# A change to a kernel

A Trainium2 kernel in raw Bass. Each change is traced through the code before it is run; then its result is given, and at the end why.

## The inputs

The reference program's inputs, by name, type and shape:

~~~text
x: float32 [4, 256, 64, 64]
L0_conv_weight: float32 [256, 256, 3, 3]
L0_conv_bias: float32 [256]
L0_conv_offset_w: float32 [18, 256, 3, 3]
L0_conv_offset_b: float32 [18]
L0_ffn_router_w: float32 [8, 256]
L0_ffn_w1: float32 [8, 256, 256]
L0_ffn_b1: float32 [8, 256]
L0_ffn_w2: float32 [8, 256, 256]
L0_ffn_b2: float32 [8, 256]
~~~

## The kernel

This version passes the check below. Parts that the changes do not touch are left out, as marked.

~~~python
import concourse.bass as bass
from concourse import mybir
from contextlib import ExitStack
B, C, HH, WW = 4, 256, 64, 64
NE, F = 8, 256
KK = 9
P = 128
CC = C // P
TOK = 512
TILES = TOK // P
ROWS = TOK // WW
GPI = HH * WW // TOK
G = B * GPI
TAPS = TILES * KK
PAIRS = TAPS // 2
HALF = TAPS // 2
SLOTS = KK
TY, TX, ENTRY = HH + 1, WW + 2, 2 * C
PY, PX = HH + 2, WW + 2
OC = 2 * KK
WI = HALF * 5
LAST_PAIR = [(KK * j + KK - 1) // 2 for j in range(TILES)]
C_BASE, C_ROW, C_IMG, C_IOTA, C_ID, C_SEL, C_PART, C_END = 0, 72, 104, 136, 144, 272, 326, 328
OM = 3 * 2 * OC
HR = ROWS // 2
A_L1 = 5
A_SOFT = A_L1 + 3
A_STAT = 1
A_L2 = A_L1 + 3
A_INIT = 8
A_COMBT = 12
LOW_PE = [0, 2, 8, 9, 10]
LOW_DVE = [m for m in range(PAIRS) if m not in LOW_PE]
A_FIN = A_L2 + 16
N_BIAS, N_BIAS_0 = SLOTS + 5, SLOTS + 17
A_OPEN = G + 2
M_HIGH, M_LOW = (4, 8), (6, 10)
def build(nc, x, conv_w, conv_b, off_w, off_b, router_w, w1, b1, w2, b2, const, out):
    f32, f32r, i32, u32 = mybir.dt.float32, mybir.dt.float32r, mybir.dt.int32, mybir.dt.uint32
    ALU, ACT, AX = mybir.AluOpType, mybir.ActivationFunctionType, mybir.AxisListType
    ds = bass.ds
    table = nc.dram_tensor("table", (B, TY, TX, 2, C), f32, kind="Internal").ap()
    table_flat = table.rearrange("b y x h (c o) -> (b y x h c) o", o=1)
    resid = nc.dram_tensor("resid", (G, P, TILES * C), f32, kind="Internal").ap()
    sets = nc.dram_tensor("sets", (G, 2, P, WI), f32, kind="Internal").ap()
    ctx = ExitStack()
    with ctx:
        def sb(name, shape, dt=f32):
            return ctx.enter_context(nc.sbuf_tensor(name, shape, dt))
        def sem(name):
            return ctx.enter_context(nc.semaphore(name))
        big = sb("big", [P, 2 * CC * PY * PX], f32r)
        NPAD = CC * PY * PX
        img_hi = big[:, 0:NPAD].rearrange("p (k y x) -> p k y x", k=CC, y=PY)
        img_lo = big[:, NPAD:2 * NPAD].rearrange("p (k y x) -> p k y x", k=CC, y=PY)
        NW = NE * 2 * 256
# ... lines 57 to 59 left out
        ow = sb("ow", [P, 3, CC, 3, 2, OC], f32r)
        rw = sb("rw", [P, CC, 2 * NE], f32r)
        work = sb("work", [P, SLOTS, 4 * C])
        xin = [work[:, q:q + 1, :].rearrange("p s (k n) -> p (s k) n", k=CC) for q in (0, 1)]
        def tok4(s):
            return work[:, s:s + 1, :].rearrange("p s (j c) -> p (s j) c", j=TILES)
        xtok, xnorm = [tok4(2), tok4(3)], [tok4(4), tok4(5)]
        samp = sb("samp", [P, 2, 2, C])
        sT_hi = sb("sT_hi", [P, 2, 2, CC, P], f32r)
        sT_lo = sb("sT_lo", [P, 2, 2, CC, P], f32r)
        set_sb = [sb("set_a", [P, WI]), sb("set_b", [P, WI])]
        moe = sb("moe", [P, 5, 1024])
# ... lines 72 to 76 left out
        hfull = moe[:, 4:5, :].rearrange("p s (u n) -> p (s u) n", u=2)
        stage_w = moe[:, :, :].rearrange("p s n -> p (s n)")
        stage_e = moe[:, 1:5, :].rearrange("p s n -> p (s n)")
        xres = sb("xres", [P, TILES, C])
        tnT_hi = sb("tnT_hi", [P, CC, TOK], f32r)
        tnT_lo = sb("tnT_lo", [P, CC, TOK], f32r)
        h_hi = sb("h_hi", [P, 2, 2, TOK], f32r)
# ... lines 84 to 90 left out
        cbias, b2_sb = cbias_sb[:, :], cbias_sb[0:3 * NE, :]
        small = sb("small", [P, 380])
        def sm(a, n):
            return small[:, a:a + n]
        stats = sm(0, 24).rearrange("p (j s) -> p j s", j=TILES)
# ... lines 96 to 104 left out
        b2_hi = big[0:3 * NE, 4 * NW + TOK:4 * NW + TOK + C]
        b2_parts = big[0:3 * NE, 4 * NW + TOK + C:4 * NW + TOK + 2 * C]
        comb24 = cst[:, 0:TILES * 3 * NE].rearrange("p (j e) -> p j e", j=TILES)
        spare = xres[:, :, :].rearrange("p j c -> p (j c)")
        _, pos, flr, gt, clp, w_hi1, w_lo0 = [spare[:, 72 * n:72 * (n + 1)] for n in range(7)]
        flr_i = spare[:, 504:576].bitcast(i32)
        t36 = spare[:, 576:612]
        set_out = spare[:, 612:612 + 2 * WI].rearrange("p (s n) -> p s n", s=2)
        samp_flat = samp[:, :, :, :].rearrange("p a q c -> p (a q c)")
        zero_sb = samp_flat[:, C:C + ENTRY]
        sel = cst[0:OM, C_SEL:C_PART].rearrange("p (x o) -> p x o", x=3)
        ps = ctx.enter_context(nc.psum_tensor("ps", [P, 8, 512], f32))
# ... lines 117 to 120 left out
        a_t1 = sem("a_t1"); a_xt = sem("a_xt"); a_ve = sem("a_ve"); a_std = sem("a_std"); a_nb = sem("a_nb"); a_xn = sem("a_xn")
        a_t2 = sem("a_t2"); a_hi = sem("a_hi"); a_lo = sem("a_lo")
        a_oc = sem("a_oc"); a_os = sem("a_os"); a_ot = sem("a_ot"); a_off = sem("a_off"); a_pos = sem("a_pos"); a_set = sem("a_set")
        s_tab = [sem("s_tab0"), sem("s_tab1")]; s_res = [sem("s_res0"), sem("s_res1")]; s_set = sem("s_set")
        s_stage = sem("s_stage"); s_ehi = sem("s_ehi"); s_elo = sem("s_elo")
        s_setl = [sem("s_setl_a"), sem("s_setl_b")]
        s_gath = [sem(f"s_gath{n}") for n in range(SLOTS)]
        s_mul = sem("s_mul"); s_acc = sem("s_acc"); s_sT = sem("s_sT"); s_shi = sem("s_shi"); s_slo = sem("s_slo")
        s_neg = sem("s_neg"); s_slp = sem("s_slp"); s_stat = sem("s_stat"); s_ident = sem("s_ident")
        s_conv = sem("s_conv"); s_ev = sem("s_ev"); s_xr = sem("s_xr"); s_xb = sem("s_xb"); s_cb = sem("s_cb")
        s_ve = sem("s_ve"); s_std = sem("s_std"); s_nb = sem("s_nb"); s_tn = sem("s_tn"); s_tnT = sem("s_tnT")
        s_tnhi = sem("s_tnhi"); s_tnneg = sem("s_tnneg"); s_tnlo = sem("s_tnlo")
        s_rt = sem("s_rt"); s_lm = sem("s_lm"); s_ex = sem("s_ex"); s_comb = sem("s_comb")
# ... lines 134 to 139 left out
        def after(e, s, v):
            if not isinstance(v, int) or v > 0:
                e.wait_ge(s, v)
        def wait_apart(e, s, v):
            e.wait_ge(s, v)
            if not isinstance(v, int):
                e.sem_inc(s_apart[e.engine], 1)
        def wait_low(e, i, m):
            if m < 0:
                i, m = i - 1, m + PAIRS
            of, s = (LOW_PE, s_slp) if m in LOW_PE else (LOW_DVE, s_slo)
            e.wait_ge(s, len(of) * i + of.index(m) + 1)
        class Chain:
            def __init__(self, e, s, start):
                self.e, self.s, self.start, self.n = e, s, start, 0
            def __call__(self, ins):
                self.n += 1
                ins.then_inc(self.s, 1)
            def wait(self, wait=None):
                (wait or type(self.e).wait_ge)(self.e, self.s, self.start + self.n)
        def splits():
            n_conv, n_off = KK * CC * C, KK * CC * OC
            def raw(a, n, w):
                return stage_w[:, a:a + n].rearrange("p (k n) -> p k n", n=w)
            def part(t, lo, w):
                return t[:, :, lo * w:(lo + 1) * w]
# ... lines 166 to 171 left out
        N_LAG, H_LAG, O_LAG, T_LAG, A_LAG = 1, 2, 4, 5, 6
        A_PEEL = A_LAG + 2
        A_STEPS = G + A_LAG
        ZEROS = 10
        def on(i, lag):
            return not isinstance(i, int) or lag <= i < G + lag
        @block.sync
        def _(sp):
            def load_x(i, q):
                b, g = i // GPI, i % GPI
                src = x.rearrange("b (k p) n -> b p k n", p=P)[ds(b, 1), :, :, ds(g * TOK, TOK)]
                sp.dma_start(xin[q], src.rearrange("a p k n -> (a p) k n")).then_inc(s_xin[q], 16)
# ... lines 184 to 186 left out
            NC_, NO_ = KK * CC * C, KK * CC * OC
# ... lines 188 to 195 left out
            for b in range(B):
                sp.dma_start(table[b, :, 0, :, :].rearrange("y h c -> y (h c)"), zero_sb[0:TY, :]).then_inc(s_tabz, 16)
                sp.dma_start(table[b, :, TX - 1, :, :].rearrange("y h c -> y (h c)"), zero_sb[0:TY, :]).then_inc(s_tabz, 16)
                sp.dma_start(table[b, 0, 1:1 + WW, 0, :], zero_sb[0:WW, 0:C]).then_inc(s_tabz, 16)
                sp.dma_start(table[b, TY - 1, 1:1 + WW, 1, :], zero_sb[0:WW, 0:C]).then_inc(s_tabz, 16)
            def phase_a(i, q, has_load=True):
                if has_load:
                    sp.wait_ge(a_t1, i + 1)
                    load_x(i + 2, q)
                if on(i, 0):
                    sp.wait_ge(a_xt, i + 1)
                    sp.dma_start(resid[ds(i, 1), :, :].rearrange("a p n -> (a p) n"),
                                 xtok[q].rearrange("p j c -> p (j c)")).then_inc(s_res[q], 16)
                if on(i, N_LAG):
                    o = i - N_LAG
                    b, g = o // GPI, o % GPI
                    sp.wait_ge(a_xn, o + 1)
                    for r in range(2):
                        for h in range(2):
                            row = g * ROWS + r + 1 - h
                            dst = table[ds(b, 1), ds(row, TILES, 2), 1:1 + WW, h, :]
                            sp.dma_start(dst.rearrange("a j x c -> x (a j) c"),
                                         xnorm[1 - q][r * WW:(r + 1) * WW, :, :]).then_inc(s_tab[1 - q], 16)
                if on(i, A_LAG):
                    sp.wait_ge(a_set, i - A_LAG + 1)
                    sp.dma_start(sets[ds(i - A_LAG, 1), :, :, :].rearrange("a s p n -> p (a s) n"),
                                 set_out).then_inc(s_set, 16)
            for i in range(A_PEEL):
                phase_a(i, i % 2)
            sp.wait_ge(s_cwhi, 5)
            sp.wait_ge(s_cwlo, 5)
            sp.dma_start(stage_e, w1).then_inc(s_stage, 16)
            with sp.Fori(A_PEEL // 2, G // 2 - 1) as two:
                for q in range(2):
                    phase_a(2 * two + q, q)
            def load_set(i, h):
                sp.dma_start(set_sb[h][:, :], sets[ds(i, 1), h, :, :].rearrange("a p n -> (a p) n")).then_inc(s_setl[h], 16)
            def load_resid(i):
                sp.dma_start(xres[:, :, :].rearrange("p j c -> p (j c)"),
                             resid[ds(i, 1), :, :].rearrange("a p n -> (a p) n")).then_inc(s_xr, 16)
            def store(i, c):
                b, g = i // GPI, i % GPI
                sp.wait_ge(s_fin, 2 * i + c + 1)
                dst = out[ds(b, 1), c * P:(c + 1) * P, ds(g * TOK, TOK)]
                sp.dma_start(dst.rearrange("a p n -> (a p) n"), ostage[:, c, :]).then_inc(s_out[c], 16)
            for i in range(G - 2, A_STEPS):
                phase_a(i, i % 2, False)
                if i == G:
                    sp.wait_ge(s_set, 16 * (G - A_LAG + 1))
                    load_set(0, 0)
                    load_set(0, 1)
            sp.wait_ge(s_set, 16 * G)
            for q in range(2):
                sp.wait_ge(s_res[q], 16 * (G // 2))
            load_resid(0)
            sp.wait_ge(s_b2, 1)
            sp.dma_start(cbias, bass.AP(conv_b.tensor, 0, [[0, P], [1, C]])).then_inc(s_cb, 16)
            sp.wait_ge(s_ehi, 1)
            sp.wait_ge(s_elo, 1)
            sp.dma_start(stage_e, w2).then_inc(s_stage, 16)
            def phase_b(i, samp_, prev, tail, next_):
                if samp_ and prev:
                    sp.wait_ge(s_acc, 6 * PAIRS * i)
                    load_set(i, 1)
                    sp.wait_ge(s_ev, 2 * i)
                    load_resid(i)
                if tail:
                    for c in range(CC):
                        store(i - 2, c)
                if next_:
                    sp.wait_ge(s_acc, 6 * (PAIRS * i + PAIRS // 2))
                    load_set(i + 1, 0)
            phase_b(0, True, False, False, True)
            phase_b(1, True, True, False, True)
            with sp.Fori(2, G - 1) as i:
                phase_b(i, True, True, True, True)
# ... lines 272 to 277 left out
        def _(pool):
            pool.memset(zero_sb, 0.0).then_inc(s_zero, 1)
            pool.memset(obias[:, :], 0.0).then_inc(s_zero, 1)
            for img in (img_hi, img_lo):
                for edge in (img[:, :, 0, :], img[:, :, PY - 1, :], img[:, :, 1:PY - 1, 0],
                             img[:, :, 1:PY - 1, PX - 1]):
                    pool.memset(edge.bitcast(f32), 0.0).then_inc(s_zero, 1)
            pool.wait_ge(s_tabz, 16 * 4 * B)
            for q in range(2):
                pool.wait_ge(s_tab[q], 16 * 4 * (G // 2))
                pool.wait_ge(s_res[q], 16 * (G // 2))
            pool.wait_ge(a_t2, G)
            def add_bias(i):
                pool.wait_ge(s_xr, 16 * (i + 1))
                pool.tensor_tensor(xres[:, :, :], xres[:, :, :],
                                   cbias.rearrange("p (a c) -> p a c", a=1).broadcast_to([P, TILES, C]),
                                   ALU.add).then_inc(s_xb, 1)
            def gathers(i, first):
                for n in range(TAPS):
                    if n == (N_BIAS_0 if first else N_BIAS):
                        if first:
                            pool.wait_ge(s_cb, 16)
                        add_bias(i)
                    if not first or n >= SLOTS:
                        wait_apart(pool, s_acc, 6 * (PAIRS * i + (n - SLOTS) // 2 + 1))
                    if n % HALF == 0:
                        wait_apart(pool, s_setl[n // HALF], 16 * (i + 1))
                    at = 4 * HALF + n % HALF
                    pool.indirect_dma_start(
                        out=work[:, n % SLOTS, :], out_offset=None, in_=table_flat,
                        in_offset=bass.IndirectOffsetOnAxis(
                            ap=set_sb[n // HALF][:, at:at + 1].bitcast(u32), axis=0),
                    ).then_inc(s_gath[n % SLOTS], 16)
            gathers(0, True)
            with pool.Fori(1, G) as i:
                gathers(i, False)
        @block.scalar
        def _(act):
            def weights_high(n):
                raw, hi, _ = splits()[n]
                act.activation(hi, raw, ACT.Copy).then_inc(s_cwhi, 1)
            act.wait_ge(s_const, 16)
            act.activation(neg[:, :], ident, ACT.Copy, scale=-1.0).then_inc(s_ident, 1)
            def phase_a(i, q):
                if on(i, 0):
                    act.wait_ge(a_t1, i + 1)
                    if not isinstance(i, int) or i >= 2:
                        act.wait_ge(s_res[q], 8 * (i - q))
                    act.activation(xtok[q], ps[:, 0:2, :].rearrange("p b (j c) -> p (b j) c", c=C), ACT.Copy).then_inc(a_xt, 1)
                if on(i, H_LAG):
                    o = i - H_LAG
                    act.wait_ge(a_t2, o + 1)
                    row = 1 + (o % GPI) * ROWS
                    for k in range(CC):
                        ins = act.activation(img_hi[:, k, ds(row, ROWS), 1:1 + WW],
                                             bank(2 + k).rearrange("p (r x) -> p r x", r=ROWS), ACT.Copy)
                    ins.then_inc(a_hi, 1)
                if on(i, N_LAG):
                    o = i - N_LAG
                    act.wait_ge(a_nb, o + 1)
                    if not isinstance(i, int) or o >= 2:
                        act.wait_ge(s_tab[1 - q], 32 * (o - (1 - q)))
                        act.wait_ge(a_t2, o - 1)
                    for j in range(TILES):
                        ins = act.activation(xnorm[1 - q][:, j, :], xtok[1 - q][:, j, :], ACT.Identity,
                                             bias=shift[:, j:j + 1], scale=rstd[:, j:j + 1])
                    ins.then_inc(a_xn, 1)
                if on(i, 0):
                    act.wait_ge(a_ve, i + 1)
                    act.activation(std, var_eps, ACT.Sqrt).then_inc(a_std, 1)
                if on(i, O_LAG):
                    o = i - O_LAG
                    act.wait_ge(a_oc, o + 1)
                    if isinstance(i, int) and o == 0:
                        act.wait_ge(s_cwlo, 3)
                    if not isinstance(i, int) or o >= 1:
                        act.wait_ge(a_ot, o)
                    act.activation(offs_sb.rearrange("p (h r) x -> p h (r x)", h=2), ps[0:OM, 4:6, 0:HR * PX],
                                   ACT.Identity, bias=obias[:, 0:1]).then_inc(a_os, 1)
# ... lines 357 to 372 left out
            def experts_high(n):
                act.wait_ge(s_stage, 16 * (n + 1))
                act.activation((w1h, w2h)[n].rearrange("p e k n -> p (e k n)"), stage_e, ACT.Copy).then_inc(s_ehi, 1)
            def first_corner(i, m, first):
                for q in range(2):
                    n = 2 * m + q
                    h, at = n // HALF, 4 * (n % HALF)
                    if q == 0 and m % (PAIRS // 2) == 0:
                        act.wait_ge(s_setl[h], 16 * (i + 1))
                    act.wait_ge(s_gath[n % SLOTS], 16 * (TILES * i + n // SLOTS + 1))
                    if q == 0 and not (first and m < 2):
                        act.wait_ge(s_sT, PAIRS * i + m - 1)
                    ins = act.activation(samp[:, m % 2, q, :], work[:, n % SLOTS, 0:C], ACT.Copy,
                                         scale=set_sb[h][:, at:at + 1])
                ins.then_inc(s_mul, 1)
            def samples_low(i, m):
                act.wait_ge(s_neg, len(LOW_PE) * i + LOW_PE.index(m) + 1)
                act.activation(sT_lo[:, m % 2, :, :, :].rearrange("p q k n -> p (q k n)"),
                               bank(m % 2), ACT.Copy).then_inc(s_slp, 1)
            def short_steps(g, a):
                if a == A_STAT + 1:
                    act.wait_ge(s_ve, g + 1)
                    act.activation(std, var_eps, ACT.Sqrt).then_inc(s_std, 1)
                if a == A_STAT + 4:
                    act.wait_ge(s_tnneg, g + 1)
                    act.activation(tnT_lo[:, :, :], ps[:, 4:6, :], ACT.Copy).then_inc(s_tnlo, 1)
                if a == A_SOFT - 1:
                    act.wait_ge(s_lm, g + 1)
                    act.activation(ex, lm, ACT.Exp).then_inc(s_ex, 1)
# ... lines 402 to 440 left out
            def phase_b(i, samp_, prev, tail, next_, first=False):
                for m in range(PAIRS):
                    if samp_:
                        if m + 1 < PAIRS:
                            first_corner(i, m + 1, first)
                        elif next_:
                            first_corner(i + 1, 0, False)
                    if samp_ and m - 1 in LOW_PE:
                        samples_low(i, m - 1)
                    elif prev and m == 0 and PAIRS - 1 in LOW_PE:
                        samples_low(i - 1, PAIRS - 1)
                    if prev:
                        short_steps(i - 1, m)
                    if samp_:
                        act.wait_ge(s_sT, PAIRS * i + m + 1)
                        if not (first and m < 2):
                            act.wait_ge(s_conv, PAIRS * i + m - 1)
                        act.activation(sT_hi[:, m % 2, :, :, :].rearrange("p q k n -> p (q k n)"),
                                       bank(m % 2), ACT.Copy).then_inc(s_shi, 1)
                    if first and A_OPEN + m < G + O_LAG:
                        phase_a(A_OPEN + m, (A_OPEN + m) % 2)
                    if first and m in M_HIGH:
                        experts_high(M_HIGH.index(m))
                    if first and m == M_HIGH[0]:
                        act.activation(b2_hi, b2_sb, ACT.Copy).then_inc(s_b2hi, 1)
                    if tail:
                        experts(i - 2, m + PAIRS)
                    if prev:
                        experts(i - 1, m)
# ... lines 470 to 479 left out
        def _(dve):
            def weights_low(n):
                raw, hi, lo = splits()[n]
                dve.wait_ge(s_cwhi, n + 1)
                dve.tensor_tensor(lo, raw, hi.bitcast(f32), ALU.subtract).then_inc(s_cwlo, 1)
            dve.wait_ge(s_const, 16)
            def pairs_of(t):
                v = t.rearrange("p (n s) -> p n s", s=2)
                return v[:, :, 0], v[:, :, 1]
            NA_IDX = 16
# ... lines 490 to 498 left out
                def two(t):
                    return t.rearrange("p (s n) -> p s n", s=2)
# ... lines 501 to 535 left out
            def phase_a(i, q):
                ch = Chain(dve, v_c, T1N * min(i, G) if isinstance(i, int) else T1N * i)
                ix = Chain(dve, v_a, NA_IDX * (i - A_LAG) if on(i, A_LAG) else 0)
                for r in range(1, 13):
                    if on(i, A_LAG) and r < 12:
                        coords(i - A_LAG, ix, r)
                    if on(i, 0):
                        if r == 2:
                            dve.wait_ge(a_xt, i + 1)
                        if r in (2, 3, 6, 7):
                            j = (2, 3, 6, 7).index(r)
                            ch(dve.bn_stats(stats[:, j, :], xtok[q][:, j, :]))
                        if r == 8:
                            ch.wait(wait_apart)
                            for j in range(TILES):
                                ch(dve.bn_aggr(mv[:, j, :], stats[:, j, :]))
                        if r == 9:
                            ch.wait()
                            dve.tensor_scalar(var_eps, mv[:, :, 1], 1e-6, None, ALU.add).then_inc(a_ve, 1)
                        if r == 11:
                            dve.wait_ge(a_std, i + 1)
                            ch(dve.reciprocal(rstd, std))
                        if r == 12:
                            ch.wait()
                            dve.scalar_tensor_tensor(shift, mv[:, :, 0], -1.0, rstd, ALU.mult, ALU.mult).then_inc(a_nb, 1)
                    if on(i, H_LAG) and r in (4, 5):
                        o, k = i - H_LAG, r - 4
                        dve.wait_ge(a_hi, o + 1)
                        row = 1 + (o % GPI) * ROWS
                        ins = dve.tensor_tensor(img_lo[:, k, ds(row, ROWS), 1:1 + WW],
                                                bank(2 + k).rearrange("p (r x) -> p r x", r=ROWS),
                                                img_hi[:, k, ds(row, ROWS), 1:1 + WW].bitcast(f32), ALU.subtract)
                        if k == CC - 1:
                            ins.then_inc(a_lo, 1)
                assert (ch.n, ix.n) == (T1N * on(i, 0), NA_IDX * on(i, A_LAG))
# ... lines 571 to 580 left out
            def experts_low(n):
                dve.wait_ge(s_ehi, n + 1)
                dve.tensor_tensor((w1l, w2l)[n].rearrange("p e k n -> p (e k n)"), stage_e,
                                  (w1h, w2h)[n].rearrange("p e k n -> p (e k n)").bitcast(f32),
                                  ALU.subtract).then_inc(s_elo, 1)
# ... lines 586 to 594 left out
            def corner(i, m, c):
                done = 6 * (PAIRS * i + m)
                if c == 1:
                    dve.wait_ge(s_mul, PAIRS * i + m + 1)
                for q in range(2):
                    n = 2 * m + q
                    at = 4 * (n % HALF) + c
                    if c > 1:
                        dve.wait_ge(s_acc, done + 2 * (c - 2) + q + 1)
                    dve.scalar_tensor_tensor(samp[:, m % 2, q, :], work[:, n % SLOTS, c * C:(c + 1) * C],
                                             set_sb[n // HALF][:, at:at + 1], samp[:, m % 2, q, :],
                                             ALU.mult, ALU.add).then_inc(s_acc, 1)
            def samples_low(i, m):
                dve.wait_ge(s_shi, PAIRS * i + m + 1)
                dve.tensor_tensor(sT_lo[:, m % 2, :, :, :].rearrange("p q k n -> p (q k n)"), bank(m % 2),
                                  sT_hi[:, m % 2, :, :, :].rearrange("p q k n -> p (q k n)").bitcast(f32),
                                  ALU.subtract).then_inc(s_slo, 1)
            def evacuate(i, h):
                dve.wait_ge(s_conv, PAIRS * i + LAST_PAIR[2 * h + 1] + 1)
                if h == 0:
                    dve.wait_ge(s_xb, i + 1)
                    after(dve, s_init, 2 * i)
                dve.tensor_tensor(x1[:, 2 * h:2 * h + 2, :], bank(2 + h).rearrange("p (j c) -> p j c", c=C),
                                  xres[:, 2 * h:2 * h + 2, :], ALU.add).then_inc(s_ev, 1)
            def statistics(i, h):
                dve.wait_ge(s_ev, 2 * i + h + 1)
                for j in (2 * h, 2 * h + 1):
                    dve.bn_stats(stats[:, j, :], x1[:, j, :]).then_inc(s_stat, 1)
# ... lines 623 to 627 left out
            def add_expert(g, s):
                e_, half = s // 2, s % 2
                dve.wait_ge(s_l2, 16 * g + s + 1)
                if s < 2:
                    dve.wait_ge(s_init, 2 * g + s + 1)
                    dve.wait_ge(s_comb, g + 1)
                for jj in range(2):
                    j = 2 * half + jj
                    ins = dve.scalar_tensor_tensor(acc[:, j, :], ps[:, 6, jj * C:(jj + 1) * C], comb[:, j, e_:e_ + 1],
                                                   acc[:, j, :], ALU.mult, ALU.add)
                ins.then_inc(s_y2d, 1)
            NB_STEP = 29
            def bc(t):
                return t.rearrange("p (j a) -> p j a", a=1).broadcast_to([P, TILES, NE])
# ... lines 642 to 723 left out
            def phase_b(i, samp_, prev, tail, first=False):
                g = i - 1
                if prev:
                    ch = Chain(dve, v_b, NB_STEP * g)
                def late(a):
                    return [(n, b) for n, b, on in ((i - 2, a + PAIRS, tail), (g, a, prev)) if on]
                for m in range(PAIRS):
                    for c in (1, 2, 3):
                        if samp_:
                            corner(i, m, c)
                        if prev:
                            short_steps(g, m, c, ch)
                    if samp_ and m - 1 in LOW_DVE:
                        samples_low(i, m - 1)
                    elif prev and m == 0 and PAIRS - 1 in LOW_DVE:
                        samples_low(g, PAIRS - 1)
                    if prev:
                        short_steps(g, m, 4, ch)
                    if first and A_OPEN + m < A_STEPS:
                        phase_a(A_OPEN + m, (A_OPEN + m) % 2)
                    if first and m in M_LOW:
                        experts_low(M_LOW.index(m))
                    if first and m == M_LOW[0]:
                        bias_parts()
                    for n, a in late(m):
                        if 0 <= a - A_L1 - 2 < 16:
                            hidden_low(n, a - A_L1 - 2)
                    if prev:
                        short_steps(g, m, 5, ch)
                    for n, a in late(m):
                        if 0 <= a - A_L2 - 1 < 16:
                            add_expert(n, a - A_L2 - 1)
                    if samp_ and m == LAST_PAIR[1] + 2:
                        evacuate(i, 0)
                    if samp_ and m == LAST_PAIR[1] + 3:
                        statistics(i, 0)
                if prev:
                    assert ch.n == NB_STEP, ch.n
            phase_b(0, True, False, False, True)
            phase_b(1, True, True, False)
            with dve.Fori(2, G) as i:
                phase_b(i, True, True, True)
            phase_b(G, False, True, True)
            phase_b(G + 1, False, False, True)
        @block.tensor
        def _(pe):
            pe.wait_ge(s_const, 16)
            def phase_a(i, q):
                if on(i, 0):
                    pe.wait_ge(s_xin[q], 8 * (i - q) + 16)
                    if not isinstance(i, int) or i >= 1:
                        pe.wait_ge(a_xt, i)
                    for j in range(TILES):
                        for k in range(CC):
                            at = (j % 2) * C + k * P
                            ins = pe.transpose(ps[:, j // 2, at:at + P], xin[q][:, k, j * P:(j + 1) * P], ident)
                    ins.then_inc(a_t1, 1)
                if on(i, O_LAG):
                    o = i - O_LAG
                    pe.wait_ge(a_lo, min(o + 2, G) if isinstance(i, int) else o + 2)
                    if not isinstance(i, int) or o >= 1:
                        pe.wait_ge(a_os, o)
                    row = (o % GPI) * ROWS
                    for half in range(2):
                        n = 0
                        for ty in range(3):
                            for k in range(CC):
                                for img in (img_hi, img_lo):
                                    ins = pe.matmul(ps[0:OM, 4 + half, 0:HR * PX],
                                                    ow[:, ty, k, :, :, :].rearrange("p x h o -> p (x h o)"),
                                                    img[:, k, ds(row + ty + half * HR, HR), :].rearrange("p r x -> p (r x)"),
                                                    start=n == 0, stop=n == 11)
                                    n += 1
                    ins.then_inc(a_oc, 1)
                if on(i, T_LAG):
                    o = i - T_LAG
                    wait_apart(pe, a_os, o + 1)
                    if not isinstance(i, int) or o >= 1:
                        wait_apart(pe, a_pos, o)
                    for r in range(ROWS):
                        j, at = r // 2, (r % 2) * WW
                        for tx in range(3):
                            ins = pe.matmul(ps[at:at + WW, 6, j * OC:(j + 1) * OC], offs_sb[:, r, tx:tx + WW],
                                            sel[:, tx, :], start=tx == 0, stop=tx == 2)
                    ins.then_inc(a_ot, 1)
                if on(i, N_LAG):
                    o = i - N_LAG
                    pe.wait_ge(a_xn, o + 1)
                    if not isinstance(i, int) or o >= 1:
                        pe.wait_ge(a_lo, o)
                    for j in range(TILES):
                        for k in range(CC):
                            ins = pe.transpose(ps[:, 2 + k, j * P:(j + 1) * P], xnorm[1 - q][:, j, k * P:(k + 1) * P], ident)
                    ins.then_inc(a_t2, 1)
# ... lines 818 to 829 left out
            def turn(b, blocks):
                for n, block_ in enumerate(blocks):
                    ins = pe.matmul(ps[:, b, n * P:(n + 1) * P], block_, ident, start=n == 0, stop=False,
                                    is_transpose=True, skip_group_check=True)
                return ins
            def transpose_pair(i, m, first):
                pe.wait_ge(s_acc, 6 * (PAIRS * i + m + 1))
                if not (first and m < 2):
                    wait_low(pe, i, m - 2)
                turn(m % 2, [samp[:, m % 2, q, k * P:(k + 1) * P] for q in range(2) for k in range(CC)]).then_inc(s_sT, 1)
            def low_pair(i, m):
                pe.wait_ge(s_shi, PAIRS * i + m + 1)
                pe.matmul(bank(m % 2), neg[:, :], sT_hi[:, m % 2, :, :, :].rearrange("p q k n -> p (q k n)"),
                          start=False, stop=True, skip_group_check=True).then_inc(s_neg, 1)
            def conv_pair(i, m, first):
                wait_low(pe, i, m)
                for q in range(2):
                    j, t = divmod(2 * m + q, KK)
                    if t == 0 and j % 2 == 0 and not first:
                        pe.wait_ge(s_ev, 2 * i + j // 2 - 1)
                    n = 0
                    for k in range(CC):
                        for h, part in ((sT_hi, 0), (sT_hi, 1), (sT_lo, 0)):
                            ins = pe.matmul(ps[:, 2 + j // 2, (j % 2) * C:(j % 2 + 1) * C], h[:, m % 2, q, k, :],
                                            cw[:, t, k, part * C:(part + 1) * C],
                                            start=t == 0 and n == 0, stop=t == KK - 1 and n == 5)
                            n += 1
                ins.then_inc(s_conv, 1)
            def hidden(g, u):
                e_, fc = u // 2, u % 2
                if not isinstance(g, int) or g > 0 or u >= 2:
                    pe.wait_ge(s_g, 16 * g + u - 1)
                if u == 0:
                    pe.wait_ge(s_tnlo, g + 1)
                n = 0
                for k in range(CC):
                    for w, t in ((w1h, tnT_hi), (w1h, tnT_lo), (w1l, tnT_hi)):
                        ins = pe.matmul(bank(4 + u % 2), w[:, e_, k, fc * P:(fc + 1) * P], t[:, k, :], start=n == 0, stop=n == 5)
                        n += 1
                ins.then_inc(s_l1, 1)
# ... lines 870 to 909 left out
            def after_conv(g, a):
                gpos = not isinstance(g, int) or g > 0
                if a == A_L1:
                    pe.wait_ge(s_tnlo, g + 1)
                    if gpos:
                        pe.wait_ge(s_cTs, g)
                    for j in range(TILES):
                        for k in range(CC):
                            for t in (tnT_hi, tnT_lo):
                                ins = pe.matmul(ps[:, 7, j * 2 * NE:(j + 1) * 2 * NE], t[:, k, j * P:(j + 1) * P],
                                                rw[:, k, :], start=k == 0 and t is tnT_hi, stop=k == 1 and t is tnT_lo)
                    ins.then_inc(s_rt, 1)
                    hidden(g, 0)
                if 0 <= a - A_L2 < 16:
                    expert_out(g, a - A_L2)
                c = a - A_FIN
                if c in (0, 1):
                    pe.wait_ge(s_y2d, 16 * (g + 1))
                    if c:
                        pe.wait_ge(s_lm, min(g + 2, G) if isinstance(g, int) else g + 2)
                    turn(6 + c, [acc[:, j, c * P:(c + 1) * P] for j in range(TILES)])
                    pe.matmul(bank(6 + c), b2_parts[:, c * P:(c + 1) * P], combT, start=False, stop=True,
                              skip_group_check=True).then_inc(s_f, 1)
            def phase_b(i, samp_, prev, tail, first=False):
                for m in range(PAIRS):
                    if prev and m == A_STAT + 4:
                        low_tokens(i - 1)
                    if samp_:
                        transpose_pair(i, m, first)
                    if tail:
                        before_conv(i - 2, m + PAIRS)
                    if prev:
                        before_conv(i - 1, m)
                    if samp_ and m >= 1:
                        conv_pair(i, m - 1, first)
                    elif prev and m == 0:
                        conv_pair(i - 1, PAIRS - 1, False)
                    if first and A_OPEN + m < A_STEPS:
                        phase_a(A_OPEN + m, (A_OPEN + m) % 2)
                    if samp_ and m in LOW_PE:
                        low_pair(i, m)
                    if tail:
                        after_conv(i - 2, m + PAIRS)
                    if prev:
                        after_conv(i - 1, m)
            phase_b(0, True, False, False, True)
            pe.wait_ge(s_elo, 2)
            pe.wait_ge(s_b2, 1)
            phase_b(1, True, True, False)
            with pe.Fori(2, G) as i:
# ... lines 960 to 985 left out
def kernel(**inputs):
# ... lines 987 to 991 left out
    def chunked(w, n):
        w = w.reshape(w.shape[:-2] + (CC, P, n))
        return np.moveaxis(w, -2, 0).reshape(P, -1)
# ... lines 995 to 1009 left out
    for name, v in laid.items():
        v = np.ascontiguousarray(v)
        arrays[f"in_{name}"] = v
        args.append(nc.dram_tensor(f"in_{name}", v.shape, mb.dt.from_np(v.dtype), kind="ExternalInput").ap())
    args.append(nc.dram_tensor("out_0", (B, C, HH * WW), mb.dt.float32, kind="ExternalOutput").ap())
# ... lines 1015 to 1018 left out
~~~

## The check

Each version is built for the chip and then run in the instruction-level simulator with its race detector on. The run must end, and the outputs must be finite and agree with the reference within bounds. A version can fail by a data race, a semaphore race, a deadlock, NaN or inf, wrong values, a read of memory that it has not written, or a refusal by the build. The simulator fills memory that was never written with NaN and refuses most reads of bytes that still belong to an earlier tile.

## Change 1, to the kernel above

~~~diff
--- before.py
+++ after.py
@@ -32,7 +32,6 @@
 LOW_PE = [0, 2, 8, 9, 10]
 LOW_DVE = [m for m in range(PAIRS) if m not in LOW_PE]
 A_FIN = A_L2 + 16
-N_BIAS, N_BIAS_0 = SLOTS + 5, SLOTS + 17
 A_OPEN = G + 2
 M_HIGH, M_LOW = (4, 8), (6, 10)
 def build(nc, x, conv_w, conv_b, off_w, off_b, router_w, w1, b1, w2, b2, const, out):
@@ -41,7 +40,6 @@
     ds = bass.ds
     table = nc.dram_tensor("table", (B, TY, TX, 2, C), f32, kind="Internal").ap()
     table_flat = table.rearrange("b y x h (c o) -> (b y x h c) o", o=1)
-    resid = nc.dram_tensor("resid", (G, P, TILES * C), f32, kind="Internal").ap()
     sets = nc.dram_tensor("sets", (G, 2, P, WI), f32, kind="Internal").ap()
     ctx = ExitStack()
     with ctx:
@@ -60,10 +58,10 @@
         ow = sb("ow", [P, 3, CC, 3, 2, OC], f32r)
         rw = sb("rw", [P, CC, 2 * NE], f32r)
         work = sb("work", [P, SLOTS, 4 * C])
-        xin = [work[:, q:q + 1, :].rearrange("p s (k n) -> p (s k) n", k=CC) for q in (0, 1)]
+        xin = [work[:, q:q + 1, :].rearrange("p s (k n) -> p (s k) n", k=CC) for q in (3, 4)]
         def tok4(s):
             return work[:, s:s + 1, :].rearrange("p s (j c) -> p (s j) c", j=TILES)
-        xtok, xnorm = [tok4(2), tok4(3)], [tok4(4), tok4(5)]
+        xtok, xnorm = [tok4(5), tok4(6)], [tok4(7), tok4(8)]
         samp = sb("samp", [P, 2, 2, C])
         sT_hi = sb("sT_hi", [P, 2, 2, CC, P], f32r)
         sT_lo = sb("sT_lo", [P, 2, 2, CC, P], f32r)
@@ -77,7 +75,7 @@
         hfull = moe[:, 4:5, :].rearrange("p s (u n) -> p (s u) n", u=2)
         stage_w = moe[:, :, :].rearrange("p s n -> p (s n)")
         stage_e = moe[:, 1:5, :].rearrange("p s n -> p (s n)")
-        xres = sb("xres", [P, TILES, C])
+        xc = sb("xc", [P, CC, TOK])
         tnT_hi = sb("tnT_hi", [P, CC, TOK], f32r)
         tnT_lo = sb("tnT_lo", [P, CC, TOK], f32r)
         h_hi = sb("h_hi", [P, 2, 2, TOK], f32r)
@@ -105,7 +103,7 @@
         b2_hi = big[0:3 * NE, 4 * NW + TOK:4 * NW + TOK + C]
         b2_parts = big[0:3 * NE, 4 * NW + TOK + C:4 * NW + TOK + 2 * C]
         comb24 = cst[:, 0:TILES * 3 * NE].rearrange("p (j e) -> p j e", j=TILES)
-        spare = xres[:, :, :].rearrange("p j c -> p (j c)")
+        spare = xc[:, :, :].rearrange("p k n -> p (k n)")
         _, pos, flr, gt, clp, w_hi1, w_lo0 = [spare[:, 72 * n:72 * (n + 1)] for n in range(7)]
         flr_i = spare[:, 504:576].bitcast(i32)
         t36 = spare[:, 576:612]
@@ -121,13 +119,13 @@
         a_t1 = sem("a_t1"); a_xt = sem("a_xt"); a_ve = sem("a_ve"); a_std = sem("a_std"); a_nb = sem("a_nb"); a_xn = sem("a_xn")
         a_t2 = sem("a_t2"); a_hi = sem("a_hi"); a_lo = sem("a_lo")
         a_oc = sem("a_oc"); a_os = sem("a_os"); a_ot = sem("a_ot"); a_off = sem("a_off"); a_pos = sem("a_pos"); a_set = sem("a_set")
-        s_tab = [sem("s_tab0"), sem("s_tab1")]; s_res = [sem("s_res0"), sem("s_res1")]; s_set = sem("s_set")
+        s_tab = [sem("s_tab0"), sem("s_tab1")]; s_set = sem("s_set")
         s_stage = sem("s_stage"); s_ehi = sem("s_ehi"); s_elo = sem("s_elo")
         s_setl = [sem("s_setl_a"), sem("s_setl_b")]
         s_gath = [sem(f"s_gath{n}") for n in range(SLOTS)]
         s_mul = sem("s_mul"); s_acc = sem("s_acc"); s_sT = sem("s_sT"); s_shi = sem("s_shi"); s_slo = sem("s_slo")
         s_neg = sem("s_neg"); s_slp = sem("s_slp"); s_stat = sem("s_stat"); s_ident = sem("s_ident")
-        s_conv = sem("s_conv"); s_ev = sem("s_ev"); s_xr = sem("s_xr"); s_xb = sem("s_xb"); s_cb = sem("s_cb")
+        s_conv = sem("s_conv"); s_ev = sem("s_ev"); s_xc = sem("s_xc"); s_xT = sem("s_xT"); s_cb = sem("s_cb")
         s_ve = sem("s_ve"); s_std = sem("s_std"); s_nb = sem("s_nb"); s_tn = sem("s_tn"); s_tnT = sem("s_tnT")
         s_tnhi = sem("s_tnhi"); s_tnneg = sem("s_tnneg"); s_tnlo = sem("s_tnlo")
         s_rt = sem("s_rt"); s_lm = sem("s_lm"); s_ex = sem("s_ex"); s_comb = sem("s_comb")
@@ -144,11 +142,17 @@
             e.wait_ge(s, v)
             if not isinstance(v, int):
                 e.sem_inc(s_apart[e.engine], 1)
+        def pe_makes_low(i, m):
+            return (isinstance(i, int) and i == 0) or m in LOW_PE
+        def low_count(i, m, of):
+            if isinstance(i, int) and i == 0:
+                return m + 1
+            return (PAIRS if of is LOW_PE else 0) + len(of) * (i - 1) + of.index(m) + 1
         def wait_low(e, i, m):
             if m < 0:
                 i, m = i - 1, m + PAIRS
-            of, s = (LOW_PE, s_slp) if m in LOW_PE else (LOW_DVE, s_slo)
-            e.wait_ge(s, len(of) * i + of.index(m) + 1)
+            by_pe = pe_makes_low(i, m)
+            e.wait_ge(s_slp if by_pe else s_slo, low_count(i, m, LOW_PE if by_pe else LOW_DVE))
         class Chain:
             def __init__(self, e, s, start):
                 self.e, self.s, self.start, self.n = e, s, start, 0
@@ -202,10 +206,6 @@
                 if has_load:
                     sp.wait_ge(a_t1, i + 1)
                     load_x(i + 2, q)
-                if on(i, 0):
-                    sp.wait_ge(a_xt, i + 1)
-                    sp.dma_start(resid[ds(i, 1), :, :].rearrange("a p n -> (a p) n"),
-                                 xtok[q].rearrange("p j c -> p (j c)")).then_inc(s_res[q], 16)
                 if on(i, N_LAG):
                     o = i - N_LAG
                     b, g = o // GPI, o % GPI
@@ -220,7 +220,13 @@
                     sp.wait_ge(a_set, i - A_LAG + 1)
                     sp.dma_start(sets[ds(i - A_LAG, 1), :, :, :].rearrange("a s p n -> p (a s) n"),
                                  set_out).then_inc(s_set, 16)
+            def load_set(i, h):
+                sp.dma_start(set_sb[h][:, :], sets[ds(i, 1), h, :, :].rearrange("a p n -> (a p) n")).then_inc(s_setl[h], 16)
             for i in range(A_PEEL):
+                if i == A_LAG + 1:
+                    sp.wait_ge(s_set, 16)
+                    load_set(0, 0)
+                    load_set(0, 1)
                 phase_a(i, i % 2)
             sp.wait_ge(s_cwhi, 5)
             sp.wait_ge(s_cwlo, 5)
@@ -228,11 +234,10 @@
             with sp.Fori(A_PEEL // 2, G // 2 - 1) as two:
                 for q in range(2):
                     phase_a(2 * two + q, q)
-            def load_set(i, h):
-                sp.dma_start(set_sb[h][:, :], sets[ds(i, 1), h, :, :].rearrange("a p n -> (a p) n")).then_inc(s_setl[h], 16)
-            def load_resid(i):
-                sp.dma_start(xres[:, :, :].rearrange("p j c -> p (j c)"),
-                             resid[ds(i, 1), :, :].rearrange("a p n -> (a p) n")).then_inc(s_xr, 16)
+            def load_again(i):
+                b, g = i // GPI, i % GPI
+                src = x.rearrange("b (k p) n -> b p k n", p=P)[ds(b, 1), :, :, ds(g * TOK, TOK)]
+                sp.dma_start(xc[:, :, :], src.rearrange("a p k n -> (a p) k n")).then_inc(s_xc, 16)
             def store(i, c):
                 b, g = i // GPI, i % GPI
                 sp.wait_ge(s_fin, 2 * i + c + 1)
@@ -240,31 +245,25 @@
                 sp.dma_start(dst.rearrange("a p n -> (a p) n"), ostage[:, c, :]).then_inc(s_out[c], 16)
             for i in range(G - 2, A_STEPS):
                 phase_a(i, i % 2, False)
-                if i == G:
-                    sp.wait_ge(s_set, 16 * (G - A_LAG + 1))
-                    load_set(0, 0)
-                    load_set(0, 1)
             sp.wait_ge(s_set, 16 * G)
-            for q in range(2):
-                sp.wait_ge(s_res[q], 16 * (G // 2))
-            load_resid(0)
-            sp.wait_ge(s_b2, 1)
-            sp.dma_start(cbias, bass.AP(conv_b.tensor, 0, [[0, P], [1, C]])).then_inc(s_cb, 16)
+            load_again(0)
             sp.wait_ge(s_ehi, 1)
             sp.wait_ge(s_elo, 1)
             sp.dma_start(stage_e, w2).then_inc(s_stage, 16)
+            sp.wait_ge(s_b2, 1)
+            sp.dma_start(cbias, bass.AP(conv_b.tensor, 0, [[0, P], [1, C]])).then_inc(s_cb, 16)
             def phase_b(i, samp_, prev, tail, next_):
                 if samp_ and prev:
                     sp.wait_ge(s_acc, 6 * PAIRS * i)
                     load_set(i, 1)
-                    sp.wait_ge(s_ev, 2 * i)
-                    load_resid(i)
                 if tail:
                     for c in range(CC):
                         store(i - 2, c)
                 if next_:
                     sp.wait_ge(s_acc, 6 * (PAIRS * i + PAIRS // 2))
                     load_set(i + 1, 0)
+                    sp.wait_ge(s_xT, 2 * (i + 1))
+                    load_again(i + 1)
             phase_b(0, True, False, False, True)
             phase_b(1, True, True, False, True)
             with sp.Fori(2, G - 1) as i:
@@ -283,21 +282,17 @@
                              img[:, :, 1:PY - 1, PX - 1]):
                     pool.memset(edge.bitcast(f32), 0.0).then_inc(s_zero, 1)
             pool.wait_ge(s_tabz, 16 * 4 * B)
-            for q in range(2):
-                pool.wait_ge(s_tab[q], 16 * 4 * (G // 2))
-                pool.wait_ge(s_res[q], 16 * (G // 2))
-            pool.wait_ge(a_t2, G)
-            def add_bias(i):
-                pool.wait_ge(s_xr, 16 * (i + 1))
-                pool.tensor_tensor(xres[:, :, :], xres[:, :, :],
-                                   cbias.rearrange("p (a c) -> p a c", a=1).broadcast_to([P, TILES, C]),
-                                   ALU.add).then_inc(s_xb, 1)
+            pool.wait_ge(a_xn, GPI + 4)
             def gathers(i, first):
                 for n in range(TAPS):
-                    if n == (N_BIAS_0 if first else N_BIAS):
-                        if first:
-                            pool.wait_ge(s_cb, 16)
-                        add_bias(i)
+                    if first and n == 3:
+                        pool.wait_ge(a_t1, G)
+                    if first and n == 5:
+                        pool.wait_ge(a_xn, G)
+                    if first and n == 7:
+                        pool.wait_ge(a_t2, G)
+                        for q in range(2):
+                            pool.wait_ge(s_tab[q], 16 * 4 * (G // 2))
                     if not first or n >= SLOTS:
                         wait_apart(pool, s_acc, 6 * (PAIRS * i + (n - SLOTS) // 2 + 1))
                     if n % HALF == 0:
@@ -321,8 +316,6 @@
             def phase_a(i, q):
                 if on(i, 0):
                     act.wait_ge(a_t1, i + 1)
-                    if not isinstance(i, int) or i >= 2:
-                        act.wait_ge(s_res[q], 8 * (i - q))
                     act.activation(xtok[q], ps[:, 0:2, :].rearrange("p b (j c) -> p (b j) c", c=C), ACT.Copy).then_inc(a_xt, 1)
                 if on(i, H_LAG):
                     o = i - H_LAG
@@ -386,7 +379,7 @@
                                          scale=set_sb[h][:, at:at + 1])
                 ins.then_inc(s_mul, 1)
             def samples_low(i, m):
-                act.wait_ge(s_neg, len(LOW_PE) * i + LOW_PE.index(m) + 1)
+                act.wait_ge(s_neg, low_count(i, m, LOW_PE))
                 act.activation(sT_lo[:, m % 2, :, :, :].rearrange("p q k n -> p (q k n)"),
                                bank(m % 2), ACT.Copy).then_inc(s_slp, 1)
             def short_steps(g, a):
@@ -445,9 +438,9 @@
                             first_corner(i, m + 1, first)
                         elif next_:
                             first_corner(i + 1, 0, False)
-                    if samp_ and m - 1 in LOW_PE:
+                    if samp_ and m >= 1 and pe_makes_low(i, m - 1):
                         samples_low(i, m - 1)
-                    elif prev and m == 0 and PAIRS - 1 in LOW_PE:
+                    elif prev and m == 0 and pe_makes_low(i - 1, PAIRS - 1):
                         samples_low(i - 1, PAIRS - 1)
                     if prev:
                         short_steps(i - 1, m)
@@ -612,10 +605,10 @@
             def evacuate(i, h):
                 dve.wait_ge(s_conv, PAIRS * i + LAST_PAIR[2 * h + 1] + 1)
                 if h == 0:
-                    dve.wait_ge(s_xb, i + 1)
                     after(dve, s_init, 2 * i)
                 dve.tensor_tensor(x1[:, 2 * h:2 * h + 2, :], bank(2 + h).rearrange("p (j c) -> p j c", c=C),
-                                  xres[:, 2 * h:2 * h + 2, :], ALU.add).then_inc(s_ev, 1)
+                                  cbias.rearrange("p (a c) -> p a c", a=1).broadcast_to([P, 2, C]),
+                                  ALU.add).then_inc(s_ev, 1)
             def statistics(i, h):
                 dve.wait_ge(s_ev, 2 * i + h + 1)
                 for j in (2 * h, 2 * h + 1):
@@ -733,9 +726,9 @@
                             corner(i, m, c)
                         if prev:
                             short_steps(g, m, c, ch)
-                    if samp_ and m - 1 in LOW_DVE:
+                    if samp_ and m >= 1 and not pe_makes_low(i, m - 1):
                         samples_low(i, m - 1)
-                    elif prev and m == 0 and PAIRS - 1 in LOW_DVE:
+                    elif prev and m == 0 and not pe_makes_low(g, PAIRS - 1):
                         samples_low(g, PAIRS - 1)
                     if prev:
                         short_steps(g, m, 4, ch)
@@ -753,6 +746,8 @@
                     for n, a in late(m):
                         if 0 <= a - A_L2 - 1 < 16:
                             add_expert(n, a - A_L2 - 1)
+                    if first and m == LAST_PAIR[1] + 2:
+                        dve.wait_ge(s_cb, 16)
                     if samp_ and m == LAST_PAIR[1] + 2:
                         evacuate(i, 0)
                     if samp_ and m == LAST_PAIR[1] + 3:
@@ -845,14 +840,17 @@
                 wait_low(pe, i, m)
                 for q in range(2):
                     j, t = divmod(2 * m + q, KK)
-                    if t == 0 and j % 2 == 0 and not first:
-                        pe.wait_ge(s_ev, 2 * i + j // 2 - 1)
+                    if t == 0 and j % 2 == 0:
+                        if not first:
+                            pe.wait_ge(s_ev, 2 * i + j // 2 - 1)
+                        pe.wait_ge(s_xc, 16 * (i + 1))
+                        turn(2 + j // 2, [xc[:, k, jj * P:(jj + 1) * P] for jj in (j, j + 1) for k in range(CC)]).then_inc(s_xT, 1)
                     n = 0
                     for k in range(CC):
                         for h, part in ((sT_hi, 0), (sT_hi, 1), (sT_lo, 0)):
                             ins = pe.matmul(ps[:, 2 + j // 2, (j % 2) * C:(j % 2 + 1) * C], h[:, m % 2, q, k, :],
                                             cw[:, t, k, part * C:(part + 1) * C],
-                                            start=t == 0 and n == 0, stop=t == KK - 1 and n == 5)
+                                            start=False, stop=t == KK - 1 and n == 5, skip_group_check=True)
                             n += 1
                 ins.then_inc(s_conv, 1)
             def hidden(g, u):
@@ -944,10 +942,10 @@
                         conv_pair(i, m - 1, first)
                     elif prev and m == 0:
                         conv_pair(i - 1, PAIRS - 1, False)
+                    if samp_ and pe_makes_low(i, m):
+                        low_pair(i, m)
                     if first and A_OPEN + m < A_STEPS:
                         phase_a(A_OPEN + m, (A_OPEN + m) % 2)
-                    if samp_ and m in LOW_PE:
-                        low_pair(i, m)
                     if tail:
                         after_conv(i - 2, m + PAIRS)
                     if prev:
~~~

### Trace

**Step 1. The diff in order.**
- Constants: `N_BIAS`, `N_BIAS_0` and the DRAM tensor `resid` go.
- `work` slots move: `xin` 0,1 to 3,4; `xtok` to 5,6; `xnorm` to 7,8.
- `xres` [P,4,256] becomes `xc` [P,2,512]; `spare` is now a view of `xc`.
- Semaphores: `s_res`, `s_xr`, `s_xb` go; `s_xc`, `s_xT` come.
- `pe_makes_low`, `low_count`: all of tile 0's low halves go through PE and ACT (`s_neg`, `s_slp`).
- SP: the `resid` store goes; `load_set(0, 0/1)` moves to step 7; `load_again` fills `xc` from `x`; the `cbias` load moves after the w2 staging.
- Pool: starts at `a_xn >= GPI + 4`, with more waits at n = 3, 5, 7; `add_bias` goes.
- ACT: the `s_res` wait goes; `samples_low` count and condition change.
- DVE: `evacuate` adds `cbias`; new `s_cb` wait.
- PE: `conv_pair` waits for `s_xc` and turns `xc` into banks 2 and 3, and its matmuls use `start=False`; `low_pair` moves ahead of `phase_a`.

**Step 2. Sizes.** G = 32, GPI = 8, TAPS = 36, PAIRS = 18, HALF = 18, A_OPEN = 34, A_STEPS = 38. `xc` has 1024 floats per partition, as `xres` had. No space question arises.

**Step 3. Slots during the early gathers.** Can a gather overwrite phase A data? n = 0..2 use slots 0..2, which phase A no longer names. n = 3,4 overwrite `xin` after `a_t1 >= 32`, its last transposes. n = 5,6 overwrite `xtok` after `a_xn >= 32`; the DVE reads of `xtok` precede `a_ve`, `a_nb` and so `a_xn`. n = 7,8 wait for `a_t2 >= 32` and `s_tab[q] >= 2048... ` as written: 16*4*16 = 1024 each. Every slot is covered.

**Step 4. Table reads by the early gathers.** Has image 0 landed at `a_xn >= 12`? Before xnorm for o = 11, ACT waits `s_tab[1] >= 32*(11-1) = 320`, five groups of 64: o = 1,3,5,7,9. For o = 10 it waits `s_tab[0] >= 320`: o = 0,2,4,6,8. Groups 0..7 are image 0, so its rows are in DRAM. The borders are covered by `s_tabz >= 256`. That tile 0's indices stay in image 0 depends on `coords`, which is left out.

**Step 5. Low-half counts.** Tile 0: `low_pair(0,m)` gives `s_neg` = m+1, and ACT waits m+1. Tile 1, m = 0: 18 + 0 + 0 + 1 = 19, the next count. DVE `s_slo` for tile 1 begins at 1. The tile 2 counts are 18+5+1 and 13+1. In tile 0, `low_pair(0,0)` waits `s_shi >= 1`, which ACT gives from `s_sT >= 1`, earlier on PE. These agree.

**Step 6. Accumulation onto the turned x.** Does the conv sum add onto x? `turn` has `start=n == 0`, so the first transpose clears the bank's bits; the Trainium skill's PSUM page says a clear bit means overwrite and that an fp32 transpose sets its bits. The following `start=False` matmuls add. Block order (jj, k) gives column (j%2)*256 + k*128, matching the conv output. Values are right. Bank 2 must be free of phase A: `pe.wait_ge(a_lo, min(o+2, G))` at step 34 (o = 30) waits for 32 before `conv_pair(0,0)`. Closed.

**Step 7. Who feeds `s_xc` for tile 0?** PE, `phase_b(0, True, False, False, True)`:
- m = 0: `transpose_pair(0,0)`, `low_pair(0,0)`, `phase_a(34)`.
- m = 1: `transpose_pair(0,1)`, then `conv_pair(0,0)`, then `low_pair(0,1)`, then `phase_a(35)`.
- m = 2: conv pair 1, then `phase_a(36)`.

In `conv_pair(0,0)`, q = 0 gives `divmod(0, 9)` = (0, 0), so `pe.wait_ge(s_xc, 16)` is executed. The only increments of `s_xc` are in `load_again`. The first, `load_again(0)`, stands after the SP loop over steps 30..37 and after `sp.wait_ge(s_set, 16 * G)`, which is 512.

**Step 8. Can `s_set` reach 512 first?** The 32nd store is at step 37, behind `sp.wait_ge(a_set, 32)`. That set is `coords(31, ...)` on DVE, step 37, at DVE m = 3. Its input is the offset result for o = 31. On PE, `on(i, T_LAG)` with o = 31 is step 36, which stands at PE m = 2. Before that, the offset convolution for o = 31 (`O_LAG`, step 35) stands at PE m = 1, after `conv_pair(0,0)`. ACT step 35 also waits `a_oc >= 32`, which PE gives only in step 35. So `a_oc` stays at 31, `a_os` cannot reach 32, and `a_ot` cannot reach 32.

**Step 9. Is there a way round?** The wait inside `coords` is not printed, but its data for o = 31 can come only from PE's matmuls into bank 6 at step 36; a set made without them would be a different fault. PE takes its instructions in order and a blocked wait holds all later matmuls. The former code had no such link: `conv_pair` did not need the residual, and only `evacuate` at m = 10 waited for `s_xb`. Moving `low_pair` ahead of `phase_a` does not bring steps 35 and 36 ahead of the conv pair.

**Step 10. The rest of the stall.** ACT at m = 2 waits `s_conv >= 1` for `sT_hi`, which never comes. DVE can pass the corners of pair 3, since `first_corner(0,3)` needs only `s_sT >= 2`, and reach step 37, where the missing offsets hold it. SP holds at `a_set >= 32`. Nothing else increments any of these semaphores.

**Step 11. Other places.** `load_again(i+1)` waits `s_xT >= 2*(i+1)`, both turns of tile i. `cbias` waits for `s_b2` from DVE m = 6, ahead of the DVE wait at m = 10. `xc` is free of `spare` uses once the sets are stored. Correction to step 3: the `s_tab` figure is 1024.

**Step 12. Weighing.** The cycle is PE `s_xc >= 16`, then SP `s_set >= 512`, then `a_set >= 32`, then PE steps 35 and 36 behind the same `s_xc` wait. It holds on every schedule. A detector that takes an indirect gather as a read of the whole table could object earlier to step 4, but the actual addresses look ordered. The forecast is a deadlock in the first trip of phase B.

Verdict before the run: it deadlocks (chance of passing: 4 in 100).

### Result

The version deadlocked.

~~~text
DeadlockException: Deadlock detected!
simulate(): machine quiescent with 41 timeline(s) still parked — deadlock:
  core 0 I-1123: parked on SemWait { wait: SyncWait { sync_type: semaphore, id: 119, ant_name: Some("a_oc"), wait_mode: sem_ge_imm, wait_value: Some(32), wait_reg: None }, receive_overhead_ns: 4 }
  core 0 I-322: parked on SemWait { wait: SyncWait { sync_type: semaphore, id: 124, ant_name: Some("a_set"), wait_mode: sem_ge_imm, wait_value: Some(31), wait_reg: None }, receive_overhead_ns: 0 }
  core 0 I-3257: parked on SemWait { wait: SyncWait { sync_type: semaphore, id: 121, ant_name: Some("a_ot"), wait_mode: sem_ge_imm, wait_value: Some(31), wait_reg: None }, receive_overhead_ns: 7 }
  core 0 I-506: parked on SemWait { wait: SyncWait { sync_type: semaphore, id: 143, ant_name: Some("s_acc"), wait_mode: sem_ge_imm, wait_value: Some(24), wait_reg: None }, receive_overhead_ns: 8 }
  core 0 I-5709: parked on SemWait { wait: SyncWait { sync_type: semaphore, id: 153, ant_name: Some("s_xc"), wait_mode: sem_ge_imm, wait_value: Some(16), wait_reg: None }, receive_overhead_ns: 29 }
[cut]
~~~

## Trying a fix

Steps 7, 8 and 12 found it: PE parks on `s_xc` 16, before steps 35 and 36. The shown waits stand earlier than step 10 expects: `a_oc` 32, `a_ot` 31, `a_set` 31. Pool's `s_acc` 24 follows. PE must issue both steps before `conv_pair(0, 0)`. The message is cut.

~~~diff
--- before.py
+++ after.py
@@ -939,4 +939,7 @@
                     if prev:
                         before_conv(i - 1, m)
+                    if first and m == 1:
+                        for n in range(A_OPEN + 1, A_STEPS):
+                            phase_a(n, n % 2)
                     if samp_ and m >= 1:
                         conv_pair(i, m - 1, first)
@@ -945,6 +948,6 @@
                     if samp_ and pe_makes_low(i, m):
                         low_pair(i, m)
-                    if first and A_OPEN + m < A_STEPS:
-                        phase_a(A_OPEN + m, (A_OPEN + m) % 2)
+                    if first and m == 0:
+                        phase_a(A_OPEN, A_OPEN % 2)
                     if tail:
                         after_conv(i - 2, m + PAIRS)
~~~

After `transpose_pair(0, 1)`, ACT can finish step 35 and DVE step 36, so PE's step 36 has its inputs. ACT's `first_corner(0, 3)` precedes its `s_conv` wait, so DVE likely reaches set 32 and SP loads `xc`. No count or space changes. The remaining risk is a hidden race in the early gathers or a wait in left-out `coords`; passing looks likely. Chance of passing: 83 in 100.

The patched version passed the check.

The pass bears out the order of PE's two steps; the patched version was not run on a chip. It cures the fault. "PE must issue both steps" is too strong: it holds only while `spare` shares `xc`, and separate scratch, if SBUF has room for it, would allow an early load. On PE, tile 0's first conv pair now comes after steps 35 and 36. The forecast's reading of `coords` rested on left-out lines.

## Why change 1 failed

The rule comes from the code: in-order streams must not wait on each other in a circle. Sharing `spare` with the residual buffer was harmless before, because the residual's first reader on this path was `add_bias` on Pool, and DVE needed its result only at m = 10, after its own last set at m = 3. The new turn put that need ahead of PE's share of the sets. A chip would hang too.

The trace in hindsight. Steps 7 and 8 decided it. Step 10 is false: "ACT at m = 2 waits `s_conv >= 1`"; ACT stops at m = 1, in step 35. So "DVE can pass the corners of pair 3" is false as well: `first_corner(0,3)` is issued at ACT's m = 2. That this call "needs only `s_sT >= 2`" is false as well: it also waits for `s_gath` of slots 6 and 7. That DVE can "reach step 37" is false too: it stops in step 36 at m = 2, on the offsets for o = 30. "SP holds at `a_set >= 32`" is false: it stops one set earlier, because those offsets already need PE's step 35. Step 12's links "`s_set >= 512`" and "`a_set >= 32`" are waits that SP never reached. Step 3's 2048 was corrected to 1024 in step 11. Step 4's tile 0 indices rested on left-out `coords`, and step 11's `s_b2` from DVE on left-out `bias_parts`. Step 12's doubt about whole-table reads did not come true: the patched version keeps the early gathers and passed with the race detector on.

To carry over. When an operand's first use moves earlier on an in-order engine, list what its load waits for and check that none of it needs work which that engine issues after the new wait. If the load is then moved forward, check what scratch still shares its destination.
